# Two cross-attentions, a feed-forward and LoRA-expert routing with layer norms

A Trainium2 kernel in raw Bass, and a series of changes to it. Each change is traced through the code, then its result is given.

The kernel walks eight blocks of 256 tokens through a software pipeline: `body(a, f, c, h)` runs attention and feed-forward for block `a`, the LoRA experts for the block before, the second attention for the one before that, and the head of the next block. The sync and scalar queues issue the DMAs, the tensor engine multiplies into the PSUM bank pairs `T_`, `I_`, `S_` and `P_`, and the scalar and vector engines evacuate them and, with gpsimd, normalise and add. Operands are kept as a high and a low float32r half, which the scalar engine rounds and the vector or gpsimd engine completes by a subtraction. Start-up tensors are laid by `temp` into a shared room, and all order between engines comes from counted semaphores such as `qh`, `hi_w` and `qstack1`.

## The inputs

The reference program's inputs, by name, type and shape:

~~~text
x: float32 [2, 1024, 256]
ctx_768: float32 [2, 64, 192]
L0_xattn_Wq: float32 [256, 256]
L0_xattn_bq: float32 [256]
L0_xattn_Wk: float32 [192, 256]
L0_xattn_bk: float32 [256]
L0_xattn_Wv: float32 [192, 256]
L0_xattn_bv: float32 [256]
L0_xattn_W1: float32 [256, 512]
L0_xattn_b1: float32 [512]
L0_xattn_W2: float32 [512, 256]
L0_xattn_b2: float32 [256]
L0_ffn_wi: float32 [1024, 256]
L0_ffn_bi: float32 [1024]
L0_ffn_wo: float32 [256, 1024]
L0_ffn_bo: float32 [256]
L0_ffn_lora_A: float32 [8, 16, 256]
L0_ffn_lora_B: float32 [8, 1024, 16]
L0_ffn_gate_w: float32 [8, 256]
L0_ffn_gate_b: float32 [8]
L1_xattn_Wq: float32 [256, 256]
L1_xattn_bq: float32 [256]
L1_xattn_Wk: float32 [192, 256]
L1_xattn_bk: float32 [256]
L1_xattn_Wv: float32 [192, 256]
L1_xattn_bv: float32 [256]
L1_ffn_weight: float32 [256, 256]
L1_ffn_disha: float32 [64, 256]
~~~

## The kernel

This version passes the check below. Parts that the changes do not touch are left out, as marked.

~~~python
import numpy as np
import concourse.bass as bass
import concourse.mybir as mybir
F32 = mybir.dt.float32
F32R = mybir.dt.float32r
U32 = mybir.dt.uint32
ALU = mybir.AluOpType
ACT = mybir.ActivationFunctionType
AX = mybir.AxisListType
P = 128
BATCH, SEQ, D = 2, 1024, 256
KEYS, DC = 64, 192
HEADS = 16
HD = D // HEADS
F1 = 512
DFF, EXPERTS, RANK = 1024, 8, 16
T = 256
NT = T // P
NBLK = BATCH * SEQ // T
BPB = SEQ // T
KC = D // P
PAIRS = HEADS // 2
PW = 2 * HD
GPC = P // PW
CK = DC // 2
NF1 = F1 // P
NFF = DFF // P
GA = EXPERTS * RANK + EXPERTS
SROWS = 3 * PW + HEADS
EPS = 1e-5
SCALE = float(HD) ** -0.5
DPAIRS = PAIRS // 2
NDF = NFF // 2
NDH = NF1 // 2
KV_S = PAIRS * P
HPC = HEADS // KC
KV_B = KC * HPC * KEYS
WIDTHS = {"wq": KC * D, "ga": KC * GA, "w1": KC * F1, "w2": NF1 * D, "lb": DFF, "wi": KC * DFF, "wo": NFF * D,
          "wc": KC * D}
CHUNKS = {"wq": KC, "ga": KC, "w1": KC, "w2": NF1, "lb": 1, "wi": KC, "wo": NFF, "wc": KC}
HIGH_ORDER = ["wq", "w1", "w2", "wi", "ga", "lb", "wo", "wc"]
FIRST = [("ident", P), ("cols", 20), ("kmask", 8), ("pmask", 2)]
KEPT = [("ones_pair", PW), ("b2row", D), ("gbrow", EXPERTS), ("eid", P)]
VROWS = [("vmask", D), ("bvrow0", D)]
PASSING = [("bvrow1", D), ("wq1t", KC * D)]
BQ, B1, BI, BK0, BK1, BQ1 = 0, 2, 6, 14, 16, 18
def build(nc, io):
    sb = lambda name, shape, dt=F32: nc.alloc_sbuf_tensor(name, [shape[0], int(np.prod(shape[1:]))], dt)
    sems = {}
    def sem(name):
        if name not in sems:
            sems[name] = nc.alloc_semaphore(name)
        return sems[name]
    def r3(t, a, lo=0, hi=None, rows=P):
        v = t[0:rows, lo:hi] if hi is not None else t[0:rows, lo:]
        return v.rearrange("p (a n) -> p a n", a=a)
    def pair(name, a, width):
        return tuple(r3(sb(f"{name}_{hl}", [P, width], F32R), a) for hl in "hl")
    def here():
        return -(-nc.sbuf_base // 32) * 32
    def over(name, shape, dt, offset):
        return nc.alloc_sbuf_tensor_at(name, [shape[0], int(np.prod(shape[1:]))], dt, offset=offset)
# ... lines 63 to 68 left out
    XTC = pair("xtc", KC, KC * T)
    XTD = pair("xtd", KC, KC * T)
    AT = pair("at", 2, 2 * T)
    ET = pair("et", 1, P)
# ... lines 73 to 76 left out
    XTF = pair("xtf", KC, KC * T)
# ... lines 78 to 85 left out
    WH = {n: r3(wh[n], CHUNKS[n]) for n in WIDTHS}
    WL = {n: r3(wl[n], CHUNKS[n]) for n in WIDTHS}
    def views(t, parts):
        out, at = {}, 0
        for n, width in parts:
            out[n] = t[:, at:at + width]
            at += width
        return out
# ... lines 94 to 101 left out
    KS = r3(ks, BATCH * PAIRS, rows=SROWS)
    kb = sb("kb", [P, BATCH * KV_B], F32R)
    KB = r3(kb, BATCH * KC)
    v0 = sb("v0", [P, BATCH * D])
    g_h, g_l = sb("g_h", [P, KC * P], F32R), sb("g_l", [P, KC * P], F32R)
    G = (r3(g_h, KC), r3(g_l, KC))
# ... lines 108 to 111 left out
    XIN, XMID, XG = r3(xin, NT), r3(xmid, NT), r3(xg, NT)
    XN = {j: r3(t, NT) for j, t in ((1, xn1), (2, xn2), (3, xn3), (4, xn4))}
    XTA = pair("xta", KC, KC * T)
    QU = pair("qu", KC, KC * T)
    OA = pair("oa", KC, KC * T)
# ... lines 117 to 122 left out
    QS = r3(stack, PAIRS, rows=SROWS)
    mx = sb("mx", [P, NT * HEADS])
    MX = r3(mx, NT)
    ex = sb("ex", [P, PAIRS * T])
    EX = r3(ex, PAIRS)
# ... lines 128 to 138 left out
    place = [room]
    def temp(name, shape, dt=F32):
        n = int(np.prod(shape[1:]))
        t = over(name, shape, dt, place[0])
        place[0] += -(-4 * n // 32) * 32
        assert place[0] <= room_end, (name, place[0] - room_end)
        return t
    a1 = temp("a1", [CK, 2 * D + 2 * BATCH * KEYS])
    kv0 = temp("kv0", [CK, 2 * D + 2 * BATCH * 2 * KEYS])
    kv1 = temp("kv1", [CK, 2 * 2 * D])
    vrows = temp("vrows", [P, sum(n for _, n in VROWS)])
    vmask, bvrow0 = (views(vrows, VROWS)[n] for n, _ in VROWS)
    passing = temp("passing", [P, sum(n for _, n in PASSING)])
    bvrow1, wq1t = (views(passing, PASSING)[n] for n, _ in PASSING)
    kt0_h, kt0_l = temp("kt0_h", [P, KC * P], F32R), temp("kt0_l", [P, KC * P], F32R)
    kd_h, kd_l = temp("kd_h", [P, BATCH * KC * P], F32R), temp("kd_l", [P, BATCH * KC * P], F32R)
    kt1 = temp("kt1", [P, KC * P])
    v1 = temp("v1", [P, BATCH * D])
    late = temp("late", [P, 2 * D])
    CTX, CTXD, WK1, WV1 = 2 * D, 2 * D, 0, 2 * D
    dr_kd = [nc.dram_tensor(n, (P, BATCH * KC * P), F32, kind="Internal").ap() for n in ("dr_kdh", "dr_kdl")]
    psT, psI, psS, psP = (nc.alloc_psum_tensor(n, [P, 1024], F32) for n in ("psT", "psI", "psS", "psP"))
    T_, I_, S_, P_ = (lambda k, t=t: t[:, 512 * k:512 * k + 512] for t in (psT, psI, psS, psP))
    as32 = lambda ap: ap.bitcast(F32)
    x_v = io["x"].rearrange("(b p t) d -> b p t d", p=P, t=NT)
    out_v = io["out"].rearrange("(b p t) d -> b p t d", p=P, t=NT)
    S = sem
    block = nc.Block()
    with block:
        @block.sync
        def _(sp):
            def load_x(b):
                if b > 0:
                    sp.wait_ge(S("ln1_xh"), b * NT)
                    sp.wait_ge(S("xres"), b)
                sp.dma_start(XIN, x_v[b]).then_inc(S("x_in"), 16)
            def stack_q(b, r):
                half = (0, 1, 0)[r]
                sp.wait_ge(S("ql" if half else "qh"), (b + 1) * KC)
                for g in range(GPC):
                    dst = stack[PW * r:PW * r + PW, :].rearrange("p (m g n) -> p m g n", m=KC, g=GPC)[:, :, g, :]
                    sp.dma_start(as32(dst), as32(QU[half][PW * g:PW * g + PW, :, :])).then_inc(S(f"qstack{r}"), 16)
            def keys_out(hl):
                sp.wait_ge(S("kd_h" if hl == 0 else "kd_l"), KC)
                sp.dma_start(dr_kd[hl], as32((kd_h, kd_l)[hl][:, :])).then_inc(S(f"kd_out{hl}"), 16)
            def keys_in(hl, r):
                sp.dma_start(as32(ks[PW * r:PW * r + PW, :]).rearrange("p (m g n) -> p m g n", g=GPC, n=P),
                             dr_kd[hl].rearrange("(g p) (m n) -> p m g n", g=GPC, n=P)).then_inc(S("ks"), 16)
            def load(n):
                sp.dma_start(raw[n][:, :], io[n]).then_inc(S("ld_" + n), 16)
            load_x(0)
            sp.dma_start(first[:, :], io["first"]).then_inc(S("ld_first"), 16)
            sp.dma_start(kept[:, :], io["kept"]).then_inc(S("ld_kept"), 16)
            sp.dma_start(kv0[:, :], io["kv0"]).then_inc(S("ld_kv0"), 16)
            sp.dma_start(vrows[:, :], io["vrows"]).then_inc(S("ld_vrows"), 16)
            keys_out(0)
            load_x(1)
            sp.wait_ge(S("kd_out0"), 16)
            keys_in(0, 0)
            keys_in(0, 1)
            keys_out(1)
            stack_q(0, 0)
            sp.wait_ge(S("kd_out1"), 16)
            keys_in(1, 2)
            stack_q(0, 1)
            load("w2")
            load("ga")
            load("wi")
            load("lb")
            load("wo")
            sp.dma_start(late[:, :], io["late"]).then_inc(S("ld_late"), 16)
            sp.dma_start(kv1[:, :], io["kv1"]).then_inc(S("ld_kv1"), 16)
            sp.dma_start(passing[:, :], io["passing"]).then_inc(S("ld_passing"), 16)
            load("wc")
            for b in range(1, NBLK):
                if b > 1:
                    load_x(b)
                stack_q(b, 0)
                stack_q(b, 2)
                stack_q(b, 1)
            sp.wait_ge(S("stored"), 16 * NBLK)
        @block.tensor
        def _(pe):
# ... lines 222 to 230 left out
            def w(name, m, n=P):
                return lambda a, c: (WH, WL)[a][name][:, c, m:m + n]
            def x_of(halves, lo=0, n=T):
                return lambda a, c: halves[a][:, c, lo:lo + n]
            def transposes(j, b, bank):
                for t in range(NT):
                    pe.wait_ge(S(f"ln{j}_xh"), b * NT + t + 1)
                    for c in range(KC):
                        last = nc.tensor.transpose(bank[:, c * T + t * P:c * T + (t + 1) * P],
                                                   XN[j][:, t, c * P:(c + 1) * P], ident)
                last.then_inc(S(f"ln{j}_T"), 1)
            def split_in(j, b):
                pe.wait_ge(S(f"ln{j}_l"), b + 1)
# ... lines 244 to 252 left out
            def a_row_scores(b, t, bank=S_):
                if t == 0:
                    pe.wait_ge(S("qh"), (b + 1) * KC)
                    if b % BPB == 0:
                        pe.wait_ge(S(f"kb{b // BPB}"), 1)
                    if b > 0:
                        pe.wait_ge(S("hs"), b * NDH)
                elif b > 0:
                    pe.wait_ge(S("mx"), b * NT + t)
                for m in range(KC):
                    last = mm(bank(m), QU[0][:, m, t * P:(t + 1) * P], KB[:, b // BPB * KC + m, :], start=True, stop=True)
                last.then_inc(S("row_sc"), 1)
            def a_max_transposes(b):
                pe.wait_ge(S("mx"), (b + 1) * NT)
                if b > 0:
                    pe.wait_ge(S("x1"), b)
                for t in range(NT):
                    last = nc.tensor.transpose(P_(1)[0:HEADS, t * P:(t + 1) * P], MX[:, t, :], ident)
                last.then_inc(S("mxT_ps"), 1)
            def a_scores(b, d):
                if d == 0:
# ... lines 274 to 276 left out
                    for r in range(3):
                        pe.wait_ge(S(f"qstack{r}"), (b + 1) * 16 * GPC)
                    pe.wait_ge(S("mstack"), b + 1)
                if d >= 2:
# ... lines 281 to 297 left out
            def a_hidden(b, u):
                if u == 0:
                    if b == 0:
                        pe.wait_ge(S("lo_w"), 2)
                    pe.wait_ge(S("ol"), (b + 1) * KC)
                for k in range(2):
                    last = three(S_(u)[:, k * T:(k + 1) * T], w("w1", (2 * u + k) * P), x_of(OA), range(KC))
                last.then_inc(S("hs_ps"), 1)
# ... lines 306 to 312 left out
            def f_gate(b, h):
# ... lines 314 to 316 left out
                if h is not None:
                    pe.wait_ge(S("ql"), (h + 1) * KC)
                for t in range(NT):
                    last = three(P_(0)[:, t * 256:t * 256 + GA], x_of(XTF, t * P, P), w("ga", 0, GA), range(KC))
                last.then_inc(S("ga_ps"), 1)
            def f_lora_transposes(b):
                pe.wait_ge(S("am"), b + 1)
                for k in range(2 * NT):
                    last = nc.tensor.transpose(T_(1)[:, k * P:(k + 1) * P], am[:, k * P:(k + 1) * P], ident)
                last.then_inc(S("amT"), 1)
# ... lines 327 to 345 left out
            def f_first(b, u):
                if u == 0:
                    if b == 0:
                        pe.wait_ge(S("lo_w"), 5)
                    pe.wait_ge(S("atl"), b + 1)
                f_lora(b, u, 0, "first_ps")
            def f_second(b, u):
                pe.wait_ge(S("r1"), b * NDF + u + 1)
                f_lora(b, u, 1, "second_ps")
            def f_out(b, t, passes=range(3)):
                if t == 0:
                    if b == 0:
                        pe.wait_ge(S("lo_wp"), 4)
                    pe.wait_ge(S("hidl"), (b + 1) * NDF)
                last = three(I_(0)[:, t * D:(t + 1) * D], x_of((HH, HL), t * P, P), w("wo", 0, D), range(NFF), passes)
                if t == NT - 1 and 2 in passes:
                    last.then_inc(S("x2_ps"), 1)
            def c_scores(b):
                split_in(3, b)
                for t in range(NT):
                    last = three(T_(0)[:, t * KEYS:(t + 1) * KEYS], x_of(XTC, t * P, P),
                                 x_of(G, b // BPB * KEYS, KEYS), range(KC))
                last.then_inc(S("sc1_ps"), 1)
            def c_transpose(b):
                pe.wait_ge(S("ex1"), b + 1)
                nc.tensor.transpose(T_(1)[:, 0:P], sc1[:, :], ident).then_inc(S("ex1T"), 1)
# ... lines 372 to 393 left out
            def values(out, w_at, b):
                for k in range(2):
                    o = CTXD + k * 2 * P + b * P
                    last = mm(out, kv0[:, o:o + P], w_at[:, k * D:(k + 1) * D], start=k == 0, stop=k == 1)
                return last
            def constant_row():
                pe.wait_ge(S("ld_wo"), 16)
                for f in range(NFF):
                    last = mm(T_(0)[:, 0:D], cols[:, BI + f:BI + f + 1].broadcast_to([P, P]),
                              raw["wo"][:, f * D:(f + 1) * D], start=f == 0, stop=f == NFF - 1)
                last.then_inc(S("crow_ps"), 1)
            def keys1():
                pe.wait_ge(S("ld_kv1"), 16)
                for m in range(KC):
                    for k in range(2):
                        last = mm(I_(0)[:, m * P:(m + 1) * P], kv1[:, WK1 + k * D + m * P:WK1 + k * D + (m + 1) * P],
                                  a1[:, CTX + k * P:CTX + (k + 1) * P], start=k == 0, stop=k == 1)
                last.then_inc(S("kt1_ps"), 1)
            def values1():
                for b in range(BATCH):
                    last = values(I_(1)[:, b * D:(b + 1) * D], kv1[:, WV1:WV1 + 2 * D], b)
                last.then_inc(S("v1_ps"), 1)
            def folded_keys():
# ... lines 417 to 428 left out
            def body(a, f, c, h):
                A_, F_, C_, H_ = (v is not None for v in (a, f, c, h))
# ... lines 431 to 460 left out
                    f_second(f, 2)
                    f_first(f, 3)
                if H_:
                    if C_:
                        pe.wait_ge(S("x3"), (c + 1) * NT)
                    transposes(1, h, T_(1))
                if A_:
                    a_hidden(a, 0)
                    a_hidden(a, 1)
                if H_:
                    a_queries(h)
                if F_:
                    f_second(f, 3)
# ... lines 474 to 481 left out
                if H_:
                    a_row_scores(h, 1)
                if F_:
                    f_out(f, 1, (0,))
                if a == 0:
                    constant_row()
                    keys1()
                    values1()
                if A_:
                    transposes(2, a, T_(1))
                if a == 0:
                    folded_keys()
                if F_:
                    f_out(f, 1, (1, 2))
                if C_:
                    c_linear(c)
                if H_:
                    a_max_transposes(h)
                if A_:
                    f_gate(a, h)
                    if a == 0:
                        pe.wait_ge(S("v1"), 1)
                        pe.wait_ge(S("gb"), 1)
                    f_base(a, 0)
# ... lines 506 to 513 left out
            pe.wait_ge(S("ld_first"), 16)
            transposes(1, 0, T_(1))
            a_queries(0)
            a_row_scores(0, 0)
            pe.wait_ge(S("kt0_l"), KC)
            a_row_scores(0, 1, I_)
            pe.wait_ge(S("ld_kv0"), 16)
            for b in range(BATCH):
                values(T_(0)[:, b * D:(b + 1) * D], kv0, b).then_inc(S("v0_ps"), 1)
            a_max_transposes(0)
            for i in range(NBLK + 2):
                body(i if i < NBLK else None, i - 1 if 1 <= i <= NBLK else None, i - 2 if i >= 2 else None,
                     i + 1 if i + 1 < NBLK else None)
        @block.scalar
        def _(act):
            A = nc.scalar.activation
            def normalise(j, b, src):
                act.wait_ge(S(f"ln{j}_nmr"), b + 1)
                for t in range(NT):
                    A(XN[j][:, t, :], src[:, t, :], ACT.Identity, scale=lnst[j][4][:, t:t + 1],
                      bias=lnst[j][5][:, t:t + 1]).then_inc(S(f"ln{j}_xh"), 1)
            def high(j, b, dst, bank):
                act.wait_ge(S(f"ln{j}_T"), b + 1)
                A(dst[0], bank.rearrange("p (c n) -> p c n", c=KC), ACT.Identity).then_inc(S(f"ln{j}_h"), 1)
            def queries(b):
                act.wait_ge(S("q_ps"), b + 1)
                for m in range(KC):
                    A(QU[0][:, m, :], P_(0)[:, m * T:(m + 1) * T], ACT.Identity,
                      bias=cols[:, BQ + m:BQ + m + 1]).then_inc(S("qh"), 1)
            def maxima(b):
                act.wait_ge(S("mxT_ps"), b + 1)
                A(QS[3 * PW:SROWS, :, :], P_(1)[0:HEADS, 0:T].unsqueeze(1).broadcast_to([HEADS, PAIRS, T]),
                  ACT.Identity).then_inc(S("mstack"), 1)
            def exps(b, d):
                act.wait_ge(S("sc"), b * DPAIRS + d + 1)
                A(EX[:, 2 * d:2 * d + 2, :], S_(d % 2).rearrange("p (k n) -> p k n", k=2), ACT.Exp,
                  scale=SCALE).then_inc(S("ex"), 1)
            def attended(b, m):
                act.wait_ge(S("o32"), b * KC + m + 1)
                A(OA[0][:, m, :], O32[:, m, :], ACT.Identity).then_inc(S("oh"), 1)
            def hidden(b, u):
                act.wait_ge(S("hs_ps"), b * NDH + u + 1)
                for k in range(2):
                    c = 2 * u + k
                    last = A(HS32[:, c, :], S_(u)[:, k * T:(k + 1) * T], ACT.Relu, bias=cols[:, B1 + c:B1 + c + 1])
                last.then_inc(S("hs"), 1)
            def hidden_high(b, u):
                act.wait_ge(S("hs"), b * NDH + u + 1)
                A(HS[0][:, 2 * u:2 * u + 2, :], HS32[:, 2 * u:2 * u + 2, :], ACT.Identity).then_inc(S("hsh"), 1)
            def sorted_exps(b):
                act.wait_ge(S("srtd"), b + 1)
                A(srte[:, :], srtd[:, :], ACT.Exp).then_inc(S("srte"), 1)
            def lora_high(b):
                act.wait_ge(S("amT"), b + 1)
                A(AT[0], T_(1).rearrange("p (c n) -> p c n", c=2), ACT.Identity).then_inc(S("ath"), 1)
            def first_relu(b, u):
                act.wait_ge(S("first_ps"), b * NDF + u + 1)
                for k in range(2):
                    f = 2 * u + k
                    last = A(R1[:, f, :], I_(u % 2)[:, k * T:(k + 1) * T], ACT.Relu, bias=cols[:, BI + f:BI + f + 1])
                last.then_inc(S("r1"), 1)
            def sum_high(b, u):
                act.wait_ge(S("hid"), b * NDF + u + 1)
                A(HH[:, 2 * u:2 * u + 2, :], R1[:, 2 * u:2 * u + 2, :], ACT.Identity).then_inc(S("hidh"), 1)
            def weights_exp(b):
                act.wait_ge(S("sc1"), b + 1)
                A(sc1[:, :], sc1[:, :], ACT.Exp).then_inc(S("ex1"), 1)
            def weights_high(b):
                act.wait_ge(S("ex1T"), b + 1)
                A(ET[0][:, 0, :], T_(1)[:, 0:P], ACT.Identity).then_inc(S("eh"), 1)
            def store(b):
                act.wait_ge(S("x4"), b + 1)
                act.dma_start(out_v[b], X4).then_inc(S("stored"), 16)
            def load(n):
                act.dma_start(raw[n][:, :], io[n]).then_inc(S("ld_" + n), 16)
            def high_weights(n):
                act.wait_ge(S("wc_sum" if n == "wc" else "ld_" + n), 1 if n == "wc" else 16)
                A(wh[n][:, :], raw[n][:, :], ACT.Identity).then_inc(S("hi_w"), 1)
            def body(a, f, c, h):
                A_, F_, C_, H_ = (v is not None for v in (a, f, c, h))
                if F_:
                    lora_high(f)
# ... lines 596 to 606 left out
                if A_:
                    exps(a, 2)
                if F_:
                    sum_high(f, 0)
                if A_:
                    exps(a, 3)
                if a == 0:
                    high_weights("w2")
                if H_:
                    normalise(1, h, XIN)
                if F_:
                    sum_high(f, 1)
                    first_relu(f, 2)
                if A_:
# ... lines 621 to 624 left out
                if H_:
                    high(1, h, XTA, T_(1))
                if a == 0:
                    high_weights("wi")
                if A_:
                    hidden(a, 0)
# ... lines 631 to 642 left out
                if C_:
                    normalise(4, c, X3)
                    high(4, c, XTD, T_(0))
                if A_:
                    normalise(2, a, XMID)
                    high(2, a, XTF, T_(1))
                if a == 0:
                    act.wait_ge(S("g_ps"), 1)
                    A(g_h[:, :], T_(0)[:, 0:KC * P], ACT.Identity).then_inc(S("g_h"), 1)
                    act.wait_ge(S("gb_ps"), 1)
                    A(gb[:, :], I_(0)[:, 0:P], ACT.Identity).then_inc(S("gb"), 1)
                if H_:
                    maxima(h)
                if F_:
                    normalise(3, f, X2)
                if A_:
                    sorted_exps(a)
                if a == 0:
                    act.wait_ge(S("v1"), 1)
                    A(v1_h[:, :], v1[:, :], ACT.Identity).then_inc(S("v1_h"), 1)
                    high_weights("wc")
                if F_:
                    high(3, f, XTC, T_(0))
                if C_:
                    store(c)
            act.dma_start(a1[:, :], io["a1"]).then_inc(S("ld_a1"), 16)
            load("wq")
            load("w1")
            high_weights("wq")
            act.wait_ge(S("kt0_ps"), 1)
            act.wait_ge(S("ld_first"), 16)
            for m in range(KC):
                A(kt0_h[:, m * P:(m + 1) * P], I_(0)[:, m * P:(m + 1) * P], ACT.Identity,
                  bias=cols[:, BK0 + m:BK0 + m + 1]).then_inc(S("kt0_h"), 1)
            normalise(1, 0, XIN)
            high(1, 0, XTA, T_(1))
            queries(0)
            act.wait_ge(S("qh"), KC)
            for g in range(GPC):
                dst = stack[2 * PW:3 * PW, :].rearrange("p (m g n) -> p m g n", m=KC, g=GPC)[:, :, g, :]
                act.dma_start(as32(dst), as32(QU[0][PW * g:PW * g + PW, :, :])).then_inc(S("qstack2"), 16)
            high_weights("w1")
            maxima(0)
            for i in range(NBLK + 2):
                body(i if i < NBLK else None, i - 1 if 1 <= i <= NBLK else None, i - 2 if i >= 2 else None,
                     i + 1 if i + 1 < NBLK else None)
        @block.vector
        def _(dve):
            V = nc.vector
            SUB, ADD, MULT, MAX = ALU.subtract, ALU.add, ALU.mult, ALU.max
            def norm_stats(j, b, src):
# ... lines 694 to 702 left out
                V.tensor_scalar(ve[:, :], mean_var[:, :, 1], EPS, None, ADD).then_inc(S(f"ln{j}_ve"), 1)
            def low(j, b, dst, bank):
                dve.wait_ge(S(f"ln{j}_h"), b + 1)
                V.tensor_tensor(dst[1], bank.rearrange("p (c n) -> p c n", c=KC), as32(dst[0]), SUB).then_inc(
                    S(f"ln{j}_l"), 1)
            def queries_low(b):
                dve.wait_ge(S("qh"), (b + 1) * KC)
                for m in range(KC):
                    V.scalar_tensor_tensor(out=QU[1][:, m, :], in0=P_(0)[:, m * T:(m + 1) * T],
                                           scalar=cols[:, BQ + m:BQ + m + 1], in1=as32(QU[0][:, m, :]),
                                           op0=ADD, op1=SUB).then_inc(S("ql"), 1)
            def row_max(b, t, ps=psS):
                dve.wait_ge(S("row_sc"), b * NT + t + 1)
                V.reduce_max(MX[:, t, :], ps[:, :].rearrange("p (h k) -> p h k", h=HEADS), AX.X).then_inc(S("mx"), 1)
            def attended(b, m):
                dve.wait_ge(S("pv"), b * KC + m + 1)
                V.reciprocal(REC[:, m, :], P_(m)[:, T:2 * T]).then_inc(S("rec"), 1)
                dve.wait_ge(S("rec"), b * KC + m + 1)
                V.tensor_tensor(O32[:, m, :], P_(m)[:, 0:T], REC[:, m, :], MULT).then_inc(S("o32"), 1)
            def first_residual(b):
                dve.wait_ge(S("x1_ps"), b + 1)
                dve.wait_ge(S("xres"), b + 1)
                if b > 0:
                    dve.wait_ge(S("xg"), b)
                V.tensor_tensor(xmid[:, :], P_(1), xr[:, :], ADD).then_inc(S("x1"), 1)
            def experts(b):
                lg3, srt3, idx3, idxf3 = (r3(t, NT) for t in (lg, srt, idx, idxf))
                ga3 = P_(0).rearrange("p (t n) -> p t n", t=NT)
                dve.wait_ge(S("ga_ps"), b + 1)
                V.tensor_tensor(lg3, ga3[:, :, EXPERTS * RANK:GA], gbrow.unsqueeze(1).broadcast_to([P, NT, EXPERTS]),
                                ADD).then_inc(S("lg"), 1)
                dve.wait_ge(S("lg"), b + 1)
                V.tensor_copy(gnum[:, :], lg3[:, :, 0])
                for t in range(NT):
                    V.max(srt3[:, t, :], lg3[:, t, :]).then_inc(S("srt"), 1)
                dve.wait_ge(S("srt"), (b + 1) * NT)
                V.tensor_tensor(r3(srtd, NT), srt3, srt3[:, :, 0:1].broadcast_to([P, NT, EXPERTS]), SUB).then_inc(
                    S("srtd"), 1)
                for t in range(NT):
                    V.max_index(idx3[:, t, :], srt3[:, t, :], lg3[:, t, :]).then_inc(S("idx"), 1)
                dve.wait_ge(S("idx"), (b + 1) * NT)
                V.tensor_copy(idxf[:, :], idx[:, :]).then_inc(S("idxf"), 1)
                dve.wait_ge(S("idxf"), b + 1)
                for q, at in ((0, 0), (1, 2 * T)):
                    for t in range(NT):
                        V.scalar_tensor_tensor(out=am[:, at + t * P:at + (t + 1) * P], in0=eid,
                                               scalar=idxf3[:, t, q:q + 1], in1=ga3[:, t, 0:P],
                                               op0=ALU.is_equal, op1=MULT).then_inc(S("masked"), 1)
                dve.wait_ge(S("masked"), (b + 1) * 2 * NT)
                V.tensor_tensor(am[:, T:2 * T], am[:, 2 * T:3 * T], am[:, 0:T], SUB).then_inc(S("am"), 1)
            def gates(b):
                dve.wait_ge(S("srte"), b + 1)
                e3 = r3(srte, NT)
                V.reduce_sum(gsum[:, :], e3, AX.X).then_inc(S("gsum"), 1)
                V.tensor_tensor(gnum[:, :], e3[:, :, 0], e3[:, :, 1], ADD).then_inc(S("gsum"), 1)
                dve.wait_ge(S("gsum"), (b + 1) * 2)
                V.reciprocal(grec[:, :], gsum[:, :]).then_inc(S("grec"), 1)
                dve.wait_ge(S("grec"), b + 1)
                V.tensor_tensor(gate[:, :], gnum[:, :], grec[:, :], MULT).then_inc(S("gate"), 1)
            def lora_low(b):
                dve.wait_ge(S("ath"), b + 1)
                V.tensor_tensor(AT[1], T_(1).rearrange("p (c n) -> p c n", c=2), as32(AT[0]), SUB).then_inc(S("atl"), 1)
            def hidden_sum(b, u):
                dve.wait_ge(S("second_ps"), b * NDF + u + 1)
# ... lines 767 to 771 left out
            def second_residual(b):
                dve.wait_ge(S("x2_ps"), b + 1)
                dve.wait_ge(S("xg"), b + 1)
                for t in range(NT):
                    V.scalar_tensor_tensor(out=X2[:, t, :], in0=I_(0)[:, t * D:(t + 1) * D], scalar=gate[:, t:t + 1],
                                           in1=XG[:, t, :], op0=MULT, op1=ADD).then_inc(S("x2"), 1)
# ... lines 778 to 786 left out
            def weights_sums(b):
                dve.wait_ge(S("ex1"), b + 1)
                V.reduce_sum(sum1[:, :], SC1, AX.X).then_inc(S("sum1"), 1)
                dve.wait_ge(S("sum1"), b + 1)
                V.reciprocal(rec1[:, :], sum1[:, :]).then_inc(S("rec1"), 1)
            def weights_low(b):
                dve.wait_ge(S("eh"), b + 1)
                V.tensor_tensor(ET[1][:, 0, :], T_(1)[:, 0:P], as32(ET[0][:, 0, :]), SUB).then_inc(S("el"), 1)
            def third_residual(b):
                dve.wait_ge(S("p1"), b + 1)
# ... lines 797 to 800 left out
            def fourth_residual(b):
                dve.wait_ge(S("x4_ps"), b + 1)
                if b > 0:
                    dve.wait_ge(S("stored"), b * 16)
                V.tensor_tensor(x4[:, :], T_(0), x3[:, :], ADD).then_inc(S("x4"), 1)
            def body(a, f, c, h):
                A_, F_, C_, H_ = (v is not None for v in (a, f, c, h))
# ... lines 808 to 849 left out
                if a == 0:
                    low_weights("ga")
                    constant()
                if A_:
                    low(2, a, XTF, T_(1))
                if a == 0:
                    low_weights("lb")
                if F_:
                    second_residual(f)
                    dve.wait_ge(S("x2"), (f + 1) * NT)
                    norm_stats(3, f, X2)
                if C_:
                    fourth_residual(c)
                if A_:
                    experts(a)
                    gates(a)
                if a == 0:
                    folded()
                if F_:
                    low(3, f, XTC, T_(0))
            def low_weights(n, k=0, parts=1):
                dve.wait_ge(S("hi_w"), HIGH_ORDER.index(n) + 1)
                at = slice(k * WIDTHS[n] // parts, (k + 1) * WIDTHS[n] // parts)
                V.tensor_tensor(wl[n][:, at], raw[n][:, at], as32(wh[n][:, at]), SUB).then_inc(S("lo_w"), 1)
            def diagonal(kd, kt, signal):
                for m in range(KC):
                    V.tensor_tensor(
                        kd[:, :].rearrange("p (b m h k) -> p b m h k", b=BATCH, m=KC, h=2)[:, :, m],
                        as32(kt[:, m * P:(m + 1) * P]).rearrange("p (b k) -> p b k", b=BATCH).unsqueeze(2).broadcast_to(
                            [P, BATCH, 2, KEYS]),
                        pmask.unsqueeze(1).unsqueeze(3).broadcast_to([P, BATCH, 2, KEYS]), MULT).then_inc(S(signal), 1)
            def first_values(b, bank):
                dve.wait_ge(S("v0_ps"), BATCH)
                at = slice(b * D, (b + 1) * D)
                V.tensor_tensor(v0[:, at], bank[:, 0:D], bvrow0, ADD).then_inc(S("v0"), 1)
                dve.wait_ge(S("v0"), b + 1)
                V.tensor_tensor(v0[:, at], v0[:, at], vmask, MULT).then_inc(S("v0_ready"), 1)
            def constant():
                dve.wait_ge(S("crow_ps"), 1)
                dve.wait_ge(S("ld_late"), 16)
                V.scalar_tensor_tensor(out=crow[:, :], in0=late[:, 0:D], scalar=2.0, in1=T_(0)[:, 0:D],
                                       op0=MULT, op1=ADD).then_inc(S("crow"), 1)
                dve.wait_ge(S("kt1_ps"), 1)
                V.tensor_tensor(r3(kt1, KC), I_(0)[:, 0:KC * P].rearrange("p (m n) -> p m n", m=KC),
                                cols[:, BK1:BK1 + KC].unsqueeze(2).broadcast_to([P, KC, P]), ADD).then_inc(S("kt1"), 1)
                dve.wait_ge(S("ld_passing"), 16)
                dve.wait_ge(S("v1_ps"), 1)
                V.tensor_tensor(r3(v1, BATCH), I_(1).rearrange("p (b n) -> p b n", b=BATCH),
                                bvrow1.unsqueeze(1).broadcast_to([P, BATCH, D]), ADD).then_inc(S("v1"), 1)
            def folded():
                dve.wait_ge(S("g_h"), 1)
                V.tensor_tensor(g_l[:, :], T_(0)[:, 0:KC * P], as32(g_h[:, :]), SUB).then_inc(S("g_l"), 1)
                dve.wait_ge(S("v1_h"), 1)
                V.tensor_tensor(v1_l[:, :], v1[:, :], as32(v1_h[:, :]), SUB).then_inc(S("v1_l"), 1)
                dve.wait_ge(S("ld_wc"), 16)
                V.tensor_tensor(r3(raw["wc"], KC), r3(raw["wc"], KC),
                                late[:, D:2 * D].unsqueeze(1).broadcast_to([P, KC, D]), ADD).then_inc(S("wc_sum"), 1)
                low_weights("wc")
            V.memset(mhalf[:, :], -0.5).then_inc(S("mhalf"), 1)
# ... lines 909 to 912 left out
            for m in range(KC):
                V.scalar_tensor_tensor(out=kt0_l[:, m * P:(m + 1) * P], in0=I_(0)[:, m * P:(m + 1) * P],
                                       scalar=cols[:, BK0 + m:BK0 + m + 1], in1=as32(kt0_h[:, m * P:(m + 1) * P]),
                                       op0=ADD, op1=SUB).then_inc(S("kt0_l"), 1)
            diagonal(kd_h, kt0_h, "kd_h")
            low(1, 0, XTA, T_(1))
            V.tensor_tensor(r3(kb, BATCH * KC)[:, 0:KC, :].rearrange("p m (h k) -> p m h k", h=8),
                            as32(kt0_h[:, :]).rearrange("p (m b k) -> p m b k", m=KC, b=BATCH)[:, :, 0].unsqueeze(
                                2).broadcast_to([P, KC, 8, KEYS]),
                            kmask.unsqueeze(1).unsqueeze(3).broadcast_to([P, KC, 8, KEYS]), MULT).then_inc(S("kb0"), 1)
            dve.wait_ge(S("kt0_l"), KC)
            diagonal(kd_l, kt0_l, "kd_l")
            V.tensor_scalar(nbi[:, :], cols[:, BI:BI + NFF], -1.0, None, MULT).then_inc(S("nbi"), 1)
            queries_low(0)
            row_max(0, 0)
            row_max(0, 1, psI)
            dve.wait_ge(S("ld_vrows"), 16)
            first_values(0, T_(0)[:, 0:D])
            low_weights("w1")
            first_values(1, T_(0)[:, D:2 * D])
            dve.wait_ge(S("nbi"), 1)
# ... lines 934 to 937 left out
        def _(pool):
            G_ = nc.gpsimd
            def scale(j, b):
                _, _, ve, nm, rs, nmr = lnst[j]
                pool.wait_ge(S(f"ln{j}_ve"), (b + 1) * 2)
                G_.tensor_tensor(rs[:, :], ve[:, :], mhalf[:, :], ALU.pow).then_inc(S(f"ln{j}_rs"), 1)
                pool.wait_ge(S(f"ln{j}_rs"), b + 1)
                G_.tensor_tensor(nmr[:, :], nm[:, :], rs[:, :], ALU.mult).then_inc(S(f"ln{j}_nmr"), 1)
            def attended_low(b, m):
                pool.wait_ge(S("oh"), b * KC + m + 1)
                G_.tensor_tensor(OA[1][:, m, :], O32[:, m, :], as32(OA[0][:, m, :]), ALU.subtract).then_inc(S("ol"), 1)
            def hidden_low(b, u):
                pool.wait_ge(S("hsh"), b * NDH + u + 1)
                two = slice(2 * u, 2 * u + 2)
                G_.tensor_tensor(HS[1][:, two, :], HS32[:, two, :], as32(HS[0][:, two, :]), ALU.subtract).then_inc(
                    S("hsl"), 1)
            def sum_low(b, u):
                pool.wait_ge(S("hidh"), b * NDF + u + 1)
                two = slice(2 * u, 2 * u + 2)
                G_.tensor_tensor(HL[:, two, :], R1[:, two, :], as32(HH[:, two, :]), ALU.subtract).then_inc(
                    S("hidl"), 1)
            def gated(b):
                pool.wait_ge(S("gate"), b + 1)
                G_.tensor_tensor(XG, crow[:, :].unsqueeze(1).broadcast_to([P, NT, D]),
                                 gate[:, :].unsqueeze(2).broadcast_to([P, NT, D]), ALU.mult).then_inc(S("gc"), 1)
                pool.wait_ge(S("x1"), b + 1)
                pool.wait_ge(S("gc"), b + 1)
                G_.tensor_tensor(xg[:, :], xg[:, :], xmid[:, :], ALU.add).then_inc(S("xg"), 1)
            def residual(b):
                if b > 0:
                    pool.wait_ge(S("x1"), b)
                pool.wait_ge(S("x_in"), (b + 1) * 16)
                G_.tensor_tensor(r3(xr, NT), XIN, b2row.unsqueeze(1).broadcast_to([P, NT, D]), ALU.add).then_inc(
                    S("xres"), 1)
            def body(a, f, c, h):
                A_, F_, C_, H_ = (v is not None for v in (a, f, c, h))
                if H_:
                    scale(1, h)
                if F_:
                    if f == 0:
                        pool.wait_ge(S("crow"), 1)
                    gated(f)
                    sum_low(f, 0)
                    sum_low(f, 1)
                if a == 0:
                    low_weights("w2", 0, 1)
                if A_:
                    attended_low(a, 0)
                    attended_low(a, 1)
                if A_:
                    hidden_low(a, 0)
                    hidden_low(a, 1)
                if a == 0:
                    low_weights("wi", 0, 2)
                if C_:
                    scale(4, c)
                if F_:
                    sum_low(f, 2)
                    sum_low(f, 3)
                if A_:
                    scale(2, a)
                if H_:
                    residual(h)
                if a == 0:
                    pool.wait_ge(S("crow_ps"), 1)
                    low_weights("wo", 0, 2)
                    low_weights("wo", 1, 2)
                if F_:
                    scale(3, f)
            def low_weights(n, k, parts):
                pool.wait_ge(S("hi_w"), HIGH_ORDER.index(n) + 1)
                at = slice(k * WIDTHS[n] // parts, (k + 1) * WIDTHS[n] // parts)
                G_.tensor_tensor(wl[n][:, at], raw[n][:, at], as32(wh[n][:, at]), ALU.subtract).then_inc(S("lo_wp"), 1)
            pool.wait_ge(S("mhalf"), 1)
            scale(1, 0)
            pool.wait_ge(S("ld_kept"), 16)
            residual(0)
            pool.wait_ge(S("ld_first"), 16)
            pool.wait_ge(S("xres"), 1)
            G_.tensor_scalar(ks[3 * PW:SROWS, :].rearrange("p (b h k) -> p b h k", b=BATCH, h=HEADS),
                             ident[0:HEADS, 0:HEADS].unsqueeze(1).unsqueeze(3).broadcast_to(
                                 [HEADS, BATCH, HEADS, KEYS]), -1.0, None, ALU.mult).then_inc(S("ks_ind"), 1)
            pool.wait_ge(S("ks_ind"), 1)
            pool.wait_ge(S("kt0_h"), KC)
            for m in range(KC):
                last = G_.tensor_tensor(
                    KB[:, KC + m, :].rearrange("p (h k) -> p h k", h=8),
                    as32(kt0_h[:, m * P + KEYS:(m + 1) * P]).unsqueeze(1).broadcast_to([P, 8, KEYS]),
                    kmask.unsqueeze(2).broadcast_to([P, 8, KEYS]), ALU.mult)
            last.then_inc(S("kb1"), 1)
# ... lines 1028 to 1030 left out
IN = ["x", "a1", "first", "kept", "wq", "kv0", "vrows", "kv1", "passing", "w1", "w2", "ga", "lb", "late", "wi", "wo",
      "wc"]
def kernel(x, ctx_768, **w):
    import concourse.bacc as bacc
    from concourse.bass_utils import run_bass_kernel_spmd
    def rows(a):
        a = np.asarray(a)
        return a.reshape(-1, P, a.shape[1]).transpose(1, 0, 2).reshape(P, -1)
    def crows(a):
        a = np.asarray(a)
        return a.reshape(2, CK, a.shape[1]).transpose(1, 0, 2).reshape(CK, -1)
    def col(v):
        return np.asarray(v).reshape(-1, P).T
    def every(v):
        return np.broadcast_to(np.asarray(v)[None, :], (P, v.shape[0]))
# ... lines 1046 to 1080 left out
    for n in IN:
        feeds[f"in_{n}"] = np.ascontiguousarray(arrays[n])
        io[n] = nc.dram_tensor(f"in_{n}", feeds[f"in_{n}"].shape, F32, kind="ExternalInput").ap()
    io["out"] = nc.dram_tensor("out", (BATCH * SEQ, D), F32, kind="ExternalOutput").ap()
# ... lines 1085 to 1088 left out
~~~

## The check

Each version is built for the chip and then run in the instruction-level simulator with its race detector on. The run must end, and the outputs must be finite and agree with the reference within bounds. A version can fail by a data race (a PSUM bank conflict among them), a semaphore race, a deadlock, NaN or inf, wrong values, a read of memory that it has not written, or a refusal by the build. The simulator fills memory that was never written with NaN and refuses most reads of bytes that still belong to an earlier tile.

## Change 1, to the kernel above

~~~diff
--- before.py
+++ after.py
@@ -879,7 +879,7 @@
                             [P, BATCH, 2, KEYS]),
                         pmask.unsqueeze(1).unsqueeze(3).broadcast_to([P, BATCH, 2, KEYS]), MULT).then_inc(S(signal), 1)
             def first_values(b, bank):
-                dve.wait_ge(S("v0_ps"), BATCH)
+                dve.wait_ge(S("v0_ps"), b + 1)
                 at = slice(b * D, (b + 1) * D)
                 V.tensor_tensor(v0[:, at], bank[:, 0:D], bvrow0, ADD).then_inc(S("v0"), 1)
                 dve.wait_ge(S("v0"), b + 1)
~~~

The change lets `first_values(b, bank)` wait for `v0_ps` at `b + 1` instead of `BATCH`, so each batch's half is taken up on its own count. Two things are to be checked: whether the vector engine's read of the first half of `T_(0)` is kept apart from the tensor engine's write of the second half, and whether `v0_ps` at `b + 1` covers every matmul into that half.

`T_(0)` is `psT[:, 0:512]`: 512 fp32 columns, 2 KiB, one PSUM bank. The tensor engine's loop `values(T_(0)[:, b * D:(b + 1) * D], kv0, b).then_inc(S("v0_ps"), 1)` writes columns 0 to 255 for batch 0, then 256 to 511 for batch 1, with no wait between the trips. `first_values(0, ...)` now waits for 1, so it may read `bank[:, 0:D]` while batch 1's columns are being written. The vector engine's earlier waits, for `row_sc` and `ld_vrows`, concern work other than `values`. The Trainium skill's page "PSUM — Partial Sum Buffer" says that two engines may not access one bank and quadrant at once, disjoint columns included.

The second place holds by itself. `values` issues two matmuls per batch, `k` = 0 and 1, and the increment sits on the last; matmuls complete in program order, so `b + 1` covers both.

The count therefore protects the bytes of a half but not the bank it shares: the vector read of batch 0 and the tensor write of batch 1 are unordered.

Verdict: it fails with a data race.

Result: the version failed with a data race.

~~~text
PsumBankConflict: PSUM bank conflict (core 0): DVE READ(psT) and the earlier PE WRITE(psT) both use PSUM bank 0, partitions 0-31, and nothing orders them: the earlier instruction is PE instruction #28 and engine DVE is only synchronized with PE instructions through #26. Two engines may not access one 2048-byte PSUM bank within the same 32-partition quadrant at the same time, reads included and whether or not their bytes overlap (here partitions 0-127 on PE and 0-127 on DVE): the bank is one single-ported RAM per partition and the hardware does not arbitrate. On trn2 the NEFF runs to completion and NRT reports TRAINIUM_NC_ERROR_TYPE_PSUM_COLLISION (NRT_EXEC_COMPLETED_WITH_ERR, code 1004), a colliding read can return corrupted data and a colliding Activation or DVE write is mostly dropped; measured for every pairing of a PE write, an Activation read or write and a DVE read or write in one block, clean across quadrants and across banks. Order the two with a semaphore wait, or put them on different banks. (neuron-cc's scheduler fences such pairs, in a pass concourse does not run; Tile serializes the accesses to each PSUM bank.)
[cut]
~~~

## Change 2, to the kernel above

~~~diff
--- before.py
+++ after.py
@@ -153,8 +153,8 @@
     kt0_h, kt0_l = temp("kt0_h", [P, KC * P], F32R), temp("kt0_l", [P, KC * P], F32R)
     kd_h, kd_l = temp("kd_h", [P, BATCH * KC * P], F32R), temp("kd_l", [P, BATCH * KC * P], F32R)
     kt1 = temp("kt1", [P, KC * P])
-    v1 = temp("v1", [P, BATCH * D])
-    late = temp("late", [P, 2 * D])
+    v1 = sb("v1", [P, BATCH * D])
+    late = sb("late", [P, 2 * D])
     CTX, CTXD, WK1, WV1 = 2 * D, 2 * D, 0, 2 * D
     dr_kd = [nc.dram_tensor(n, (P, BATCH * KC * P), F32, kind="Internal").ap() for n in ("dr_kdh", "dr_kdl")]
     psT, psI, psS, psP = (nc.alloc_psum_tensor(n, [P, 1024], F32) for n in ("psT", "psI", "psS", "psP"))
@@ -172,10 +172,10 @@
                     sp.wait_ge(S("ln1_xh"), b * NT)
                     sp.wait_ge(S("xres"), b)
                 sp.dma_start(XIN, x_v[b]).then_inc(S("x_in"), 16)
-            def stack_q(b, r):
+            def stack_q(b, r, groups=range(GPC)):
                 half = (0, 1, 0)[r]
                 sp.wait_ge(S("ql" if half else "qh"), (b + 1) * KC)
-                for g in range(GPC):
+                for g in groups:
                     dst = stack[PW * r:PW * r + PW, :].rearrange("p (m g n) -> p m g n", m=KC, g=GPC)[:, :, g, :]
                     sp.dma_start(as32(dst), as32(QU[half][PW * g:PW * g + PW, :, :])).then_inc(S(f"qstack{r}"), 16)
             def keys_out(hl):
@@ -193,21 +193,19 @@
             sp.dma_start(vrows[:, :], io["vrows"]).then_inc(S("ld_vrows"), 16)
             keys_out(0)
             load_x(1)
+            keys_out(1)
             sp.wait_ge(S("kd_out0"), 16)
             keys_in(0, 0)
             keys_in(0, 1)
-            keys_out(1)
-            stack_q(0, 0)
             sp.wait_ge(S("kd_out1"), 16)
             keys_in(1, 2)
-            stack_q(0, 1)
-            load("w2")
+            stack_q(0, 0)
+            stack_q(0, 1, (0, 1))
+            load("wi")
+            load("wo")
             load("ga")
-            load("wi")
             load("lb")
-            load("wo")
             sp.dma_start(late[:, :], io["late"]).then_inc(S("ld_late"), 16)
-            sp.dma_start(kv1[:, :], io["kv1"]).then_inc(S("ld_kv1"), 16)
             sp.dma_start(passing[:, :], io["passing"]).then_inc(S("ld_passing"), 16)
             load("wc")
             for b in range(1, NBLK):
@@ -404,6 +402,7 @@
                 last.then_inc(S("crow_ps"), 1)
             def keys1():
                 pe.wait_ge(S("ld_kv1"), 16)
+                pe.wait_ge(S("mx"), NT)
                 for m in range(KC):
                     for k in range(2):
                         last = mm(I_(0)[:, m * P:(m + 1) * P], kv1[:, WK1 + k * D + m * P:WK1 + k * D + (m + 1) * P],
@@ -464,6 +463,9 @@
                     if C_:
                         pe.wait_ge(S("x3"), (c + 1) * NT)
                     transposes(1, h, T_(1))
+                if a == 0:
+                    keys1()
+                    values1()
                 if A_:
                     a_hidden(a, 0)
                     a_hidden(a, 1)
@@ -485,8 +487,6 @@
                     f_out(f, 1, (0,))
                 if a == 0:
                     constant_row()
-                    keys1()
-                    values1()
                 if A_:
                     transposes(2, a, T_(1))
                 if a == 0:
@@ -517,10 +517,10 @@
             a_row_scores(0, 0)
             pe.wait_ge(S("kt0_l"), KC)
             a_row_scores(0, 1, I_)
+            a_max_transposes(0)
             pe.wait_ge(S("ld_kv0"), 16)
             for b in range(BATCH):
                 values(T_(0)[:, b * D:(b + 1) * D], kv0, b).then_inc(S("v0_ps"), 1)
-            a_max_transposes(0)
             for i in range(NBLK + 2):
                 body(i if i < NBLK else None, i - 1 if 1 <= i <= NBLK else None, i - 2 if i >= 2 else None,
                      i + 1 if i + 1 < NBLK else None)
@@ -863,10 +863,10 @@
                 if A_:
                     experts(a)
                     gates(a)
-                if a == 0:
+                if F_:
+                    low(3, f, XTC, T_(0))
+                if f == 0:
                     folded()
-                if F_:
-                    low(3, f, XTC, T_(0))
             def low_weights(n, k=0, parts=1):
                 dve.wait_ge(S("hi_w"), HIGH_ORDER.index(n) + 1)
                 at = slice(k * WIDTHS[n] // parts, (k + 1) * WIDTHS[n] // parts)
@@ -896,9 +896,10 @@
                 dve.wait_ge(S("v1_ps"), 1)
                 V.tensor_tensor(r3(v1, BATCH), I_(1).rearrange("p (b n) -> p b n", b=BATCH),
                                 bvrow1.unsqueeze(1).broadcast_to([P, BATCH, D]), ADD).then_inc(S("v1"), 1)
-            def folded():
+            def folded_low():
                 dve.wait_ge(S("g_h"), 1)
                 V.tensor_tensor(g_l[:, :], T_(0)[:, 0:KC * P], as32(g_h[:, :]), SUB).then_inc(S("g_l"), 1)
+            def folded():
                 dve.wait_ge(S("v1_h"), 1)
                 V.tensor_tensor(v1_l[:, :], v1[:, :], as32(v1_h[:, :]), SUB).then_inc(S("v1_l"), 1)
                 dve.wait_ge(S("ld_wc"), 16)
~~~

The change gives `v1` and `late` their own space, reorders loads, stacking and `keys1`, splits `folded_low` from `folded`, and moves `folded` to `f == 0`. Two things are to be checked: whether `qstack1`, `ld_w2` and `ld_kv1` each still receive every increment their waiters need, and whether `g_l`, `v1_h` and `wc_sum` are each produced without a circular wait between `folded` and the scalar engine.

`GPC` is 128 // 32 = 4, so `a_scores` waits for `qstack1` at 64 in block 0. `stack_q(0, 1, (0, 1))` starts two copies, worth 32; the scalar prologue's copies raise only `qstack2`. The next `qstack1` copies are block 1's, on the sync queue behind `stack_q(b, 0)` and its wait for `qh` at 4. `queries(1)` raises that after `a_queries(h)`, which follows `transposes(1, h, T_(1))`. Those wait for `ln1_xh` at 3, which `normalise(1, h, XIN)` raises only after `exps(a, 3)`, hence after block 0's scores. The scores wait for 64 and the count stands at 32: the circle is closed.

The diff also deletes the `w2` and `kv1` loads and adds none, but `high_weights("w2")` and `keys1()` come after those scores.

At the second place, `high_weights("wc")` stays under `a == 0` and waits for `wc_sum`, while `folded()` now follows `low(3, f, XTC, T_(0))`, which needs `ln3_h` from the scalar engine's next body. That is a second circle, behind the point where body 0 already stands still.

Verdict: it deadlocks.

Result: the version deadlocked.

~~~text
DeadlockException: Deadlock detected!
simulate(): machine quiescent with 34 timeline(s) still parked — deadlock:
  core 0 I-105: parked on SemWait { wait: SyncWait { sync_type: semaphore, id: 112, ant_name: Some("qh"), wait_mode: sem_ge_imm, wait_value: Some(4), wait_reg: None }, receive_overhead_ns: 0 }
  core 0 I-276: parked on SemWait { wait: SyncWait { sync_type: semaphore, id: 115, ant_name: Some("qstack1"), wait_mode: sem_ge_imm, wait_value: Some(64), wait_reg: None }, receive_overhead_ns: 12 }
  core 0 I-3045: parked on SemWait { wait: SyncWait { sync_type: semaphore, id: 139, ant_name: Some("sc"), wait_mode: sem_ge_imm, wait_value: Some(1), wait_reg: None }, receive_overhead_ns: 8 }
[cut]
~~~

## Change 3, to the kernel above

~~~diff
--- before.py
+++ after.py
@@ -879,7 +879,7 @@
                             [P, BATCH, 2, KEYS]),
                         pmask.unsqueeze(1).unsqueeze(3).broadcast_to([P, BATCH, 2, KEYS]), MULT).then_inc(S(signal), 1)
             def first_values(b, bank):
-                dve.wait_ge(S("v0_ps"), BATCH)
+                dve.wait_ge(S("v0_ps"), b + 1)
                 at = slice(b * D, (b + 1) * D)
                 V.tensor_tensor(v0[:, at], bank[:, 0:D], bvrow0, ADD).then_inc(S("v0"), 1)
                 dve.wait_ge(S("v0"), b + 1)
@@ -1013,7 +1013,6 @@
             pool.wait_ge(S("ld_kept"), 16)
             residual(0)
             pool.wait_ge(S("ld_first"), 16)
-            pool.wait_ge(S("xres"), 1)
             G_.tensor_scalar(ks[3 * PW:SROWS, :].rearrange("p (b h k) -> p b h k", b=BATCH, h=HEADS),
                              ident[0:HEADS, 0:HEADS].unsqueeze(1).unsqueeze(3).broadcast_to(
                                  [HEADS, BATCH, HEADS, KEYS]), -1.0, None, ALU.mult).then_inc(S("ks_ind"), 1)
~~~

The change lowers the `v0_ps` wait in `first_values` to `b + 1` and drops the gpsimd wait on `xres` before the indicator rows of `ks` are written. Two things are to be checked: whether reading batch 0's half of `T_(0)` is ordered against the tensor engine's write of the other half, and whether the `ks` write touches no bytes that `residual(0)` reads or writes.

`T_(0)` is one 2 KiB bank, and `values` fills its columns 0 to 255 and then 256 to 511, one count of `v0_ps` each. With `b + 1`, `first_values(0, ...)` reads the bank after count 1, unordered against the second write. That is a bank collision, but it lies behind `row_max(0, 1, psI)`, at the end of a normalise, transpose, query and score chain that starts from `scale(1, 0)`.

On gpsimd `residual(0)` and the `ks` write follow `scale(1, 0)` directly. `residual(0)` writes `xr` on 128 partitions; `ks[3 * PW:SROWS, :]` is rows 96 to 111 of another buffer, so no bytes are shared. The `ks` write, however, is done by core 0, which writes partitions 96 to 111, where core 6 writes its share of `xr`.

The Trainium skill's page "GPSIMD Engine Reference" says that a core starts the next instruction once its own share is done. Only `ld_first`, a load's count, now stands between, so two cores can write the same 16 partitions at once.

Verdict: it fails with a data race.

Result: the version failed with a data race.

~~~text
RaceCondition: Serialization hazard (Pool instruction with Q7 core 6 writing SBUF partitions 96-111 then Pool instruction with Q7 core 0 writing SBUF partitions 96-111): the earlier instruction is Pool instruction #8 and engine Pool is only synchronized with Pool instructions through #6 when the current instruction issues; two Q7 cores both reading, or both writing, the same 16 SBUF partitions at the same time can corrupt data and hang the Pool engine (seen on trn2 hardware). Make the Pool engine wait for the earlier instruction's completion before it issues the current one.
Earlier instruction:
I-4737 :  PL TensorTensor wait:S[x_in]>=16 out=[dt.float32@xr_set:[[512, 128], [1, 512]]] in=[dt.float32@xin_set:[[512, 128], [1, 512]], dt.float32@kept_set+32:[[424, 128], [0, 2], [1, 256]]] op=AluOpType.add  update:S[xres]++1
Current instruction:
[cut]
~~~

## Change 4, to the kernel above

~~~diff
--- before.py
+++ after.py
@@ -916,12 +916,12 @@
                                        op0=ADD, op1=SUB).then_inc(S("kt0_l"), 1)
             diagonal(kd_h, kt0_h, "kd_h")
             low(1, 0, XTA, T_(1))
+            dve.wait_ge(S("kt0_l"), KC)
+            diagonal(kd_l, kt0_l, "kd_l")
             V.tensor_tensor(r3(kb, BATCH * KC)[:, 0:KC, :].rearrange("p m (h k) -> p m h k", h=8),
                             as32(kt0_h[:, :]).rearrange("p (m b k) -> p m b k", m=KC, b=BATCH)[:, :, 0].unsqueeze(
                                 2).broadcast_to([P, KC, 8, KEYS]),
                             kmask.unsqueeze(1).unsqueeze(3).broadcast_to([P, KC, 8, KEYS]), MULT).then_inc(S("kb0"), 1)
-            dve.wait_ge(S("kt0_l"), KC)
-            diagonal(kd_l, kt0_l, "kd_l")
             V.tensor_scalar(nbi[:, :], cols[:, BI:BI + NFF], -1.0, None, MULT).then_inc(S("nbi"), 1)
             queries_low(0)
             row_max(0, 0)
@@ -1014,6 +1014,7 @@
             residual(0)
             pool.wait_ge(S("ld_first"), 16)
             pool.wait_ge(S("xres"), 1)
+            pool.wait_ge(S("kb0"), 1)
             G_.tensor_scalar(ks[3 * PW:SROWS, :].rearrange("p (b h k) -> p b h k", b=BATCH, h=HEADS),
                              ident[0:HEADS, 0:HEADS].unsqueeze(1).unsqueeze(3).broadcast_to(
                                  [HEADS, BATCH, HEADS, KEYS]), -1.0, None, ALU.mult).then_inc(S("ks_ind"), 1)
~~~

The change moves the `kt0_l` wait and `diagonal(kd_l, ...)` ahead of the `kb0` write on the vector engine, and makes gpsimd wait for `kb0` before writing the `ks` indicator rows. Two things are to be checked: whether everything the vector engine awaits before raising `kb0` is independent of gpsimd work behind the new wait, and whether `diagonal(kd_l, ...)` reads `kt0_l` only after all `KC` writes complete.

Ahead of `kb0` the vector engine now passes `low(1, 0, XTA, T_(1))`, which waits for `ln1_h` at 1, and `dve.wait_ge(S("kt0_l"), KC)`. `ln1_h` comes from the scalar engine's `high(1, 0, XTA, T_(1))`, which needs `ln1_T` from the transposes, which need `ln1_xh` from `normalise(1, 0, XIN)`, which needs `ln1_nmr` from gpsimd's `scale(1, 0)`. That call stands before `residual(0)` and before the new `pool.wait_ge(S("kb0"), 1)`. `kt0_l` is raised by the vector engine itself. What gpsimd does behind the wait, `ks_ind` and `kb1`, feeds none of this, so there is no circle. The wait for `xres` stays, so `residual(0)` is complete before `ks` is written.

`kt0_l` gets one increment per trip of `for m in range(KC)`, two in all. The wait for `KC` = 2 stands directly before `diagonal(kd_l, kt0_l, "kd_l")`, so both halves are complete, as a read after a write on one engine needs.

The later `kb0` line reads `kt0_h` and `kmask`, which `diagonal` does not write, and `a_row_scores(0, 0)` still waits for `kb0`.

Verdict: it passes the check.

Result: the version passed the check.

## Change 5, to the kernel above

~~~diff
--- before.py
+++ after.py
@@ -657,12 +657,12 @@
                     normalise(3, f, X2)
                 if A_:
                     sorted_exps(a)
-                if a == 0:
+                if F_:
+                    high(3, f, XTC, T_(0))
+                if f == 0:
                     act.wait_ge(S("v1"), 1)
                     A(v1_h[:, :], v1[:, :], ACT.Identity).then_inc(S("v1_h"), 1)
                     high_weights("wc")
-                if F_:
-                    high(3, f, XTC, T_(0))
                 if C_:
                     store(c)
             act.dma_start(a1[:, :], io["a1"]).then_inc(S("ld_a1"), 16)
@@ -676,6 +676,9 @@
                   bias=cols[:, BK0 + m:BK0 + m + 1]).then_inc(S("kt0_h"), 1)
             normalise(1, 0, XIN)
             high(1, 0, XTA, T_(1))
+            load("w2")
+            act.dma_start(kv1[:, :], io["kv1"]).then_inc(S("ld_kv1"), 16)
+            high_weights("w1")
             queries(0)
             act.wait_ge(S("qh"), KC)
             for g in range(GPC):
~~~

The change moves the scalar engine's `v1_h` write and `high_weights("wc")` to `f == 0`, after `high(3, ...)`, and adds `w2` and `kv1` loads and a `high_weights("w1")` before `queries(0)`. Two things are to be checked: whether `v1_h` can be raised without vector work that follows `folded()`, and whether the awaited counts of `hi_w`, `ld_w2` and `ld_kv1` still identify completed, unshared writes.

The scalar engine now reaches its `v1_h` line in body 1, after `normalise(3, f, X2)`, which waits for `ln3_nmr`. That needs `scale(3, f)`, which needs the vector engine's `norm_stats(3, f, X2)` in body 1. `folded()` is still under `a == 0` on the vector engine, ahead of that, and waits for `v1_h`. This is a closed circle, but the prologue breaks before body 1.

There `high_weights("w1")` now runs twice: before `queries(0)` and again after the `qstack2` copies, where its only wait, `ld_w1` at 16, is already met. The first run raises `hi_w` to 2 and so releases the vector engine's `low_weights("w1")`, which reads `raw["w1"]` and `wh["w1"]` and writes `wl["w1"]`. No line orders the second run against it. The `crow_ps` wait before `low_weights("wo", 0, 2)` shows that a low half takes over its raw weight's bytes, so the second run reads `raw["w1"]` and rewrites `wh["w1"]` across that subtraction.

The doubled `w2` and `kv1` loads share counts too, but the sync queue's copies sit behind its `kd_out1` and `ql` waits.

Verdict: it fails with a data race.

Result: the version failed with a data race.

~~~text
RaceCondition: Single-core race (core 0)
READ(raw_w1_52) without proper synchronization with prior op WRITE(w1_l) which is DVE instruction #24, but this READ is only synchronized with DVE instructions through #13.
Prior Instruction I-3716 : DVE TensorTensor wait:S[hi_w]>=2 out=[dt.float32r@w1_l_set:[[1024, 128], [1, 1024]]] in=[dt.float32@raw_w1_52_set:[[1024, 128], [1, 1024]], dt.float32@w1_h_set:[[1024, 128], [1, 1024]]] op=AluOpType.subtract  update:S[lo_w]++1
Current Instruction I-3050 : ACT Activation wait:S[ld_w1]>=16 out=[dt.float32r@w1_h_set:[[1024, 128], [1, 1024]]] in=[dt.float32@raw_w1_52_set:[[1024, 128], [1, 1024]], 0, 1, 0] func=ActivationFunctionType.Identity  update:S[hi_w]++1
~~~

## Change 6, on top of change 4

~~~diff
--- before.py
+++ after.py
@@ -153,8 +153,8 @@
     kt0_h, kt0_l = temp("kt0_h", [P, KC * P], F32R), temp("kt0_l", [P, KC * P], F32R)
     kd_h, kd_l = temp("kd_h", [P, BATCH * KC * P], F32R), temp("kd_l", [P, BATCH * KC * P], F32R)
     kt1 = temp("kt1", [P, KC * P])
-    v1 = temp("v1", [P, BATCH * D])
-    late = temp("late", [P, 2 * D])
+    v1 = sb("v1", [P, BATCH * D])
+    late = sb("late", [P, 2 * D])
     CTX, CTXD, WK1, WV1 = 2 * D, 2 * D, 0, 2 * D
     dr_kd = [nc.dram_tensor(n, (P, BATCH * KC * P), F32, kind="Internal").ap() for n in ("dr_kdh", "dr_kdl")]
     psT, psI, psS, psP = (nc.alloc_psum_tensor(n, [P, 1024], F32) for n in ("psT", "psI", "psS", "psP"))
@@ -172,10 +172,10 @@
                     sp.wait_ge(S("ln1_xh"), b * NT)
                     sp.wait_ge(S("xres"), b)
                 sp.dma_start(XIN, x_v[b]).then_inc(S("x_in"), 16)
-            def stack_q(b, r):
+            def stack_q(b, r, groups=range(GPC)):
                 half = (0, 1, 0)[r]
                 sp.wait_ge(S("ql" if half else "qh"), (b + 1) * KC)
-                for g in range(GPC):
+                for g in groups:
                     dst = stack[PW * r:PW * r + PW, :].rearrange("p (m g n) -> p m g n", m=KC, g=GPC)[:, :, g, :]
                     sp.dma_start(as32(dst), as32(QU[half][PW * g:PW * g + PW, :, :])).then_inc(S(f"qstack{r}"), 16)
             def keys_out(hl):
@@ -193,21 +193,19 @@
             sp.dma_start(vrows[:, :], io["vrows"]).then_inc(S("ld_vrows"), 16)
             keys_out(0)
             load_x(1)
+            keys_out(1)
             sp.wait_ge(S("kd_out0"), 16)
             keys_in(0, 0)
             keys_in(0, 1)
-            keys_out(1)
-            stack_q(0, 0)
             sp.wait_ge(S("kd_out1"), 16)
             keys_in(1, 2)
-            stack_q(0, 1)
-            load("w2")
+            stack_q(0, 0)
+            stack_q(0, 1, (0, 1))
+            load("wi")
+            load("wo")
             load("ga")
-            load("wi")
             load("lb")
-            load("wo")
             sp.dma_start(late[:, :], io["late"]).then_inc(S("ld_late"), 16)
-            sp.dma_start(kv1[:, :], io["kv1"]).then_inc(S("ld_kv1"), 16)
             sp.dma_start(passing[:, :], io["passing"]).then_inc(S("ld_passing"), 16)
             load("wc")
             for b in range(1, NBLK):
@@ -517,10 +515,10 @@
             a_row_scores(0, 0)
             pe.wait_ge(S("kt0_l"), KC)
             a_row_scores(0, 1, I_)
+            a_max_transposes(0)
             pe.wait_ge(S("ld_kv0"), 16)
             for b in range(BATCH):
                 values(T_(0)[:, b * D:(b + 1) * D], kv0, b).then_inc(S("v0_ps"), 1)
-            a_max_transposes(0)
             for i in range(NBLK + 2):
                 body(i if i < NBLK else None, i - 1 if 1 <= i <= NBLK else None, i - 2 if i >= 2 else None,
                      i + 1 if i + 1 < NBLK else None)
@@ -586,6 +584,9 @@
                 act.dma_start(out_v[b], X4).then_inc(S("stored"), 16)
             def load(n):
                 act.dma_start(raw[n][:, :], io[n]).then_inc(S("ld_" + n), 16)
+            def stack_q(half, r, g):
+                dst = stack[PW * r:PW * r + PW, :].rearrange("p (m g n) -> p m g n", m=KC, g=GPC)[:, :, g, :]
+                act.dma_start(as32(dst), as32(QU[half][PW * g:PW * g + PW, :, :])).then_inc(S(f"qstack{r}"), 16)
             def high_weights(n):
                 act.wait_ge(S("wc_sum" if n == "wc" else "ld_" + n), 1 if n == "wc" else 16)
                 A(wh[n][:, :], raw[n][:, :], ACT.Identity).then_inc(S("hi_w"), 1)
@@ -610,8 +611,6 @@
                     sum_high(f, 0)
                 if A_:
                     exps(a, 3)
-                if a == 0:
-                    high_weights("w2")
                 if H_:
                     normalise(1, h, XIN)
                 if F_:
@@ -657,12 +656,12 @@
                     normalise(3, f, X2)
                 if A_:
                     sorted_exps(a)
-                if a == 0:
+                if F_:
+                    high(3, f, XTC, T_(0))
+                if f == 0:
                     act.wait_ge(S("v1"), 1)
                     A(v1_h[:, :], v1[:, :], ACT.Identity).then_inc(S("v1_h"), 1)
                     high_weights("wc")
-                if F_:
-                    high(3, f, XTC, T_(0))
                 if C_:
                     store(c)
             act.dma_start(a1[:, :], io["a1"]).then_inc(S("ld_a1"), 16)
@@ -676,13 +675,18 @@
                   bias=cols[:, BK0 + m:BK0 + m + 1]).then_inc(S("kt0_h"), 1)
             normalise(1, 0, XIN)
             high(1, 0, XTA, T_(1))
+            load("w2")
+            act.dma_start(kv1[:, :], io["kv1"]).then_inc(S("ld_kv1"), 16)
+            high_weights("w1")
             queries(0)
             act.wait_ge(S("qh"), KC)
             for g in range(GPC):
-                dst = stack[2 * PW:3 * PW, :].rearrange("p (m g n) -> p m g n", m=KC, g=GPC)[:, :, g, :]
-                act.dma_start(as32(dst), as32(QU[0][PW * g:PW * g + PW, :, :])).then_inc(S("qstack2"), 16)
-            high_weights("w1")
+                stack_q(0, 2, g)
+            act.wait_ge(S("ql"), KC)
+            for g in (2, 3):
+                stack_q(1, 1, g)
             maxima(0)
+            high_weights("w2")
             for i in range(NBLK + 2):
                 body(i if i < NBLK else None, i - 1 if 1 <= i <= NBLK else None, i - 2 if i >= 2 else None,
                      i + 1 if i + 1 < NBLK else None)
@@ -853,6 +857,7 @@
                 if A_:
                     low(2, a, XTF, T_(1))
                 if a == 0:
+                    folded_low()
                     low_weights("lb")
                 if F_:
                     second_residual(f)
@@ -863,10 +868,10 @@
                 if A_:
                     experts(a)
                     gates(a)
-                if a == 0:
+                if F_:
+                    low(3, f, XTC, T_(0))
+                if f == 0:
                     folded()
-                if F_:
-                    low(3, f, XTC, T_(0))
             def low_weights(n, k=0, parts=1):
                 dve.wait_ge(S("hi_w"), HIGH_ORDER.index(n) + 1)
                 at = slice(k * WIDTHS[n] // parts, (k + 1) * WIDTHS[n] // parts)
@@ -896,9 +901,10 @@
                 dve.wait_ge(S("v1_ps"), 1)
                 V.tensor_tensor(r3(v1, BATCH), I_(1).rearrange("p (b n) -> p b n", b=BATCH),
                                 bvrow1.unsqueeze(1).broadcast_to([P, BATCH, D]), ADD).then_inc(S("v1"), 1)
-            def folded():
+            def folded_low():
                 dve.wait_ge(S("g_h"), 1)
                 V.tensor_tensor(g_l[:, :], T_(0)[:, 0:KC * P], as32(g_h[:, :]), SUB).then_inc(S("g_l"), 1)
+            def folded():
                 dve.wait_ge(S("v1_h"), 1)
                 V.tensor_tensor(v1_l[:, :], v1[:, :], as32(v1_h[:, :]), SUB).then_inc(S("v1_l"), 1)
                 dve.wait_ge(S("ld_wc"), 16)
~~~

The change moves `v1` and `late` out of the temporary room, shares early loads and query stacking between the two DMA-issuing queues, and defers `folded()` and its scalar counterpart to `f == 0`. Two things are to be checked: whether `v1`, `late` and `raw["wc"]` stay intact until their deferred readers finish, and whether the two queues' `qstack1` copies cover each group exactly once before `a_scores` reads `stack`.

`v1` and `late` now come from `sb`, so each has bytes of its own instead of a place in the room. `v1` is written in `constant()` in body 0; its readers in body 1 are the scalar engine's `v1_h` line, after `v1` at 1, and `folded()`, after `v1_h` at 1. `late` is loaded by one DMA and only read after that. For `raw["wc"]`, `folded()` waits for `ld_wc`, adds in place and raises `wc_sum`; `high_weights("wc")` waits for that, and `low_weights("wc")` for `hi_w` at 8. `folded()` follows `low(3, f, XTC, T_(0))`, whose `ln3_h` the scalar engine raises before `v1_h`, so no circle forms.

`stack_q(0, 1, (0, 1))` on the sync queue copies groups 0 and 1 of `QU[1]`; the scalar loop `for g in (2, 3)` copies the other two. Both wait for `ql` at 2, and the slices `[:, :, g, :]` are disjoint. Four copies give 64, exactly the `16 * GPC` awaited, so every one must land. Block 1's copies need `qh` at 4, and block 1 is normalised only after `exps(a, 3)`, so they cannot fill the count.

Verdict: it passes the check.

Result: the version passed the check.
